# Layer norms, a Mamba block and gated channel mixing over batch pairs

A Trainium2 kernel in raw Bass, and a series of changes to it. Each change is traced through the code, then its result is given.

The kernel handles two batch rows per body and pipelines three stages: body `w` runs the front of pair `w`, the scan of pair `w - 1` and the back of pair `w - 2`, each body walking 32 steps `n`. Bodies 0, 1, `pairs` and `pairs + 1` fill and empty the pipeline with some of the flags `front`, `scan` and `back` off. The tensor engine does transposes, projections and state sums, the vector engine scans and normalizes, the scalar engine evaluates table functions, the pool does products and residual adds, and the sync queue loads `xf` and `xb` and stores `o`. Every engine runs its own instruction stream, and counting semaphores whose target values are computed from `w` and `n` order them. The single buffers `x1` and `o` are reused in each body from 2 on, guarded by `out_made` and `out_stored`.

## The inputs

The reference program's inputs, by name, type and shape:

~~~text
L0_attn_x: float32 [16, 512, 128]
L0_attn_ln_gamma: float32 [128]
L0_attn_ln_beta: float32 [128]
L0_attn_in_proj_w: float32 [512, 128]
L0_attn_conv_w: float32 [256, 4]
L0_attn_conv_b: float32 [256]
L0_attn_x_proj_w: float32 [40, 256]
L0_attn_dt_proj_w: float32 [256, 8]
L0_attn_dt_proj_b: float32 [256]
L0_attn_A_log: float32 [256, 16]
L0_attn_D: float32 [256]
L0_attn_out_proj_w: float32 [128, 256]
L0_ffn_W_r: float32 [128, 128]
L0_ffn_W_k: float32 [128, 128]
L0_ffn_W_v: float32 [128, 128]
L0_ffn_mu_r: float32 [128]
L0_ffn_mu_k: float32 [128]
~~~

## The kernel

This version passes the check below.

~~~python
from contextlib import ExitStack
import concourse.bass as bass
from concourse import mybir
FP32 = mybir.dt.float32
BF16 = mybir.dt.bfloat16
ALU = mybir.AluOpType
ACT = mybir.ActivationFunctionType
EPS = 1e-5
EXP_LN_SET = "natural_log_exp_and_others"
P = 128
L = 512
S = 16
HALVES = 2
TAPS = 4
RANK = 8
TILES = L // P
PT = 2 * TILES
STEPS = 2 * S
LAG = 2
GROUPS = ["outproj1", "front_tr0", "front_tr1", "conv00", "conv01", "conv10", "conv11",
          "z00", "z01", "z10", "z11", "back_tr0", "back_tr1", "key0", "key1", "gate0", "gate1",
          "xproj0", "xproj1", "outproj0", "dt00", "dt01", "dt10", "dt11", "value0", "value1"]
PER_BANK = len(GROUPS) // 2
def bank_of(group):
    return GROUPS.index(group) % 2
def count_of(group, w):
    return w * PER_BANK + (GROUPS.index(group) // 2 + 1)
def wait(engine, semaphore, value):
    if not isinstance(value, int) or value > 0:
        engine.wait_ge(semaphore, value)
def mamba_sandwich(nc, x, ln_gamma, ln_beta, in_proj_w, conv_w, conv_b, x_proj_w, dt_proj_w,
                   dt_proj_b, A_log, D, out_proj_w, W_r, W_k, W_v, mu_r, mu_k, out):
    pairs = x.shape[0] // 2
    x_pairs = x.rearrange("(w b) (j p) d -> w p (b j) d", b=2, p=P)
    out_pairs = out.rearrange("(w b) (j p) d -> w p (b j) d", b=2, p=P)
    ctx = ExitStack()
    with ctx:
        def sb(name, shape, dt=FP32):
            return ctx.enter_context(nc.sbuf_tensor(name, shape, dt))
        def sem(name):
            return ctx.enter_context(nc.semaphore(name))
        in_w = sb("in_w", [P, 4, P])
        conv_taps = sb("conv_taps", [P, HALVES, TAPS])
        conv_bias = sb("conv_bias", [P, HALVES])
        xp_rows = sb("xp_rows", [P, HALVES * P])
        dt_w_rows = sb("dt_w_rows", [P, HALVES, RANK])
        dt_bias = sb("dt_bias", [P, HALVES])
        a_log = sb("a_log", [P, HALVES, S])
        d_skip = sb("d_skip", [P, HALVES])
        out_w = sb("out_w", [P, HALVES * P])
        mix_w = sb("mix_w", [P, 3, P])
        mix_mu = sb("mix_mu", [P, 2])
        gamma_beta = sb("gamma_beta", [P, 2])
        ident = sb("ident", [P, P])
        ident_bf = sb("ident_bf", [P, P], BF16)
        pick = sb("pick", [P, 2 * S], BF16)
        spread = sb("spread", [P, 2 * S, P], BF16)
        eps_col = sb("eps_col", [P, 1])
        one_col = sb("one_col", [P, 1])
        tap_wT = sb("tap_wT", [P, HALVES, TAPS, P])
        z_wT = sb("z_wT", [P, HALVES, P])
        xp_wT = sb("xp_wT", [P, HALVES, P])
        dt_wT = sb("dt_wT", [RANK, HALVES, P])
        neg_a = sb("neg_a", [P, HALVES, S])
        out_wT = sb("out_wT", [P, HALVES, P])
        mix_wT = sb("mix_wT", [P, 3, P])
        one_minus_mu = sb("one_minus_mu", [P, 2])
        mix_now = sb("mix_now", [P, 2, P])
        mix_before = sb("mix_before", [P, 2, P])
        xf = sb("xf", [P, PT, P])
        hn = sb("hn", [P, PT, P])
        tap_w = hn[:].rearrange("p (h k) d -> p h k d", h=HALVES)
        hT = sb("hT", [P, 2, L])
        xc = [sb(f"xc{i}", [P, HALVES, 2, L]) for i in range(2)]
        zs = [sb(f"zs{i}", [P, HALVES, 2, L]) for i in range(2)]
        dt = [sb(f"dt{i}", [P, HALVES, 2, L]) for i in range(2)]
        dtu = [sb(f"dtu{i}", [P, HALVES, 2, L]) for i in range(2)]
        parts = [sb(f"parts{i}", [P, 2, L], BF16) for i in range(2)]
        rest = sb("rest", [P, 2, L])
        dt_low = sb("dt_low", [RANK, 2, L])
        soft = sb("soft", [P, 2, HALVES, L])
        soft_ln = sb("soft_ln", [P, HALVES, L])
        soft_lin = sb("soft_lin", [P, HALVES, L])
        dbu = sb("dbu", [P, 2, HALVES, L])
        h = sb("h", [P, 4, HALVES, L])
        c_sb = sb("c_sb", [P, 4, L])
        prod = sb("prod", [P, 2, HALVES, L])
        xb = sb("xb", [P, PT, P])
        yg = sb("yg", [P, HALVES, L])
        v = sb("v", [P, PT, P])
        x1 = sb("x1", [P, PT, P])
        f = v
        fT = sb("fT", [P, 2, L + 1])
        key = sb("key", [P, 2, L])
        gate = sb("gate", [P, PT, P])
        o = sb("o", [P, PT, P])
        def stat_tiles(name):
            return {k: sb(f"{name}_{k}", [P, PT] + ([6] if k == "bn" else []))
                    for k in ("bn", "sum2", "dif", "m2", "sq", "var", "ln", "rstd", "shift")}
        st_front, st_attn, st_mid, st_out = (stat_tiles(n) for n in ("front", "attn", "mid", "out"))
        r1 = [sb(f"r1_{i}", [P, PT]) for i in range(2)]
        r1_sq = sb("r1_sq", [P, PT])
        var_u = sb("var_u", [P, PT])
        ln_u = sb("ln_u", [P, PT])
        r2 = sb("r2", [P, PT])
        r1_back = sb("r1_back", [P, PT])
        bank = [ctx.enter_context(nc.psum_tensor(f"bank{i}", [P, L], FP32)) for i in range(8)]
        misc, da, y_acc, b_ps, c_ps = bank[0:2], bank[2:4], bank[4:6], bank[6], bank[7]
        weights_in, weights_cleared = sem("weights_in"), sem("weights_cleared")
        ident_made, consts_made, scaled_w = sem("ident_made"), sem("consts_made"), sem("scaled_w")
        w_transposed, w_drained, a_made = sem("w_transposed"), sem("w_drained"), sem("a_made")
        spread_made, mix_made = sem("spread_made"), sem("mix_made")
        filled = [sem("misc_filled0"), sem("misc_filled1")]
        drained = [sem("misc_drained0"), sem("misc_drained1")]
        xf_in, xb_in, out_stored = sem("xf_in"), sem("xb_in"), sem("out_stored")
        front_stat, front_rstd, hn_made = sem("front_stat"), sem("front_rstd"), sem("hn_made")
        silu_made, key_squared, soft_exp, ln_made = sem("silu_made"), sem("key_squared"), sem("soft_exp"), sem("ln_made")
        hi_made, parts_made, soft_made, dtu_made = sem("hi_made"), sem("parts_made"), sem("soft_made"), sem("dtu_made")
        b_spread, c_spread, c_copied = sem("b_spread"), sem("c_spread"), sem("c_copied")
        da_made, dbu_made, scanned = sem("da_made"), sem("dbu_made"), sem("scanned")
        prod_made, y_added = sem("prod_made"), sem("y_added")
        y_taken, y_gated, r1_kept, v_made = sem("y_taken"), sem("y_gated"), sem("r1_kept"), sem("v_made")
        attn_stat, attn_rstd, x1_scaled, x1_made = sem("attn_stat"), sem("attn_rstd"), sem("x1_scaled"), sem("x1_made")
        mid_stat, mid_rstd, f_made = sem("mid_stat"), sem("mid_rstd"), sem("f_made")
        out_stat, out_rstd, o_scaled, out_made = sem("out_stat"), sem("out_rstd"), sem("o_scaled"), sem("out_made")
        front_shift, attn_shift, mid_shift, out_shift = (sem(f"{n}_shift") for n in ("front", "attn", "mid", "out"))
        def bodies(engine, body):
            body(0, 0, front=True, scan=False, back=False)
            body(1, 1, front=True, scan=True, back=False)
            with engine.Fori(2, pairs, 2) as w:
                body(w, 0, front=True, scan=True, back=True)
                body(w + 1, 1, front=True, scan=True, back=True)
            body(pairs, 0, front=False, scan=True, back=True)
            body(pairs + 1, 1, front=False, scan=False, back=True)
        block = ctx.enter_context(nc.Block())
        @block.sync
        def _(sp):
            def load_column(dst, vector):
                sp.dma_start(dst, vector.rearrange("(h p) -> p h", p=P),
                             allow_slow_non_contiguous=True).then_inc(weights_in, 16)
            sp.dma_start(xf[:], x_pairs[0]).then_inc(xf_in, 16)
            sp.dma_start(in_w[:], in_proj_w.rearrange("(c p) d -> p c d", p=P)).then_inc(weights_in, 16)
            sp.dma_start(conv_taps[:], conv_w.rearrange("(h p) k -> p h k", p=P)).then_inc(weights_in, 16)
            load_column(conv_bias[:], conv_b)
            sp.dma_start(dt_w_rows[:], dt_proj_w.rearrange("(h p) r -> p h r", p=P)).then_inc(weights_in, 16)
            load_column(dt_bias[:], dt_proj_b)
            sp.dma_start(a_log[:], A_log.rearrange("(h p) s -> p h s", p=P)).then_inc(weights_in, 16)
            load_column(d_skip[:], D)
            sp.dma_start(out_w[:], out_proj_w).then_inc(weights_in, 16)
            for i, wt in enumerate((W_r, W_k, W_v)):
                sp.dma_start(mix_w[:, i, :], wt).then_inc(weights_in, 16)
            for i, mu in enumerate((mu_r, mu_k)):
                load_column(mix_mu[:, i:i + 1], mu)
            for i, g in enumerate((ln_gamma, ln_beta)):
                load_column(gamma_beta[:, i:i + 1], g)
            sp.wait_ge(weights_cleared, 1)
            sp.dma_start(xp_rows[0:RANK, :], x_proj_w[0:RANK, :]).then_inc(weights_in, 16)
            for i in range(1, 4):
                sp.dma_start(xp_rows[32 * i:32 * i + 2 * S, :],
                             x_proj_w[RANK:RANK + 2 * S, :]).then_inc(weights_in, 16)
            def body(w, par, front, scan, back):
                if front and not (isinstance(w, int) and w >= pairs - 1):
                    sp.wait_ge(hn_made, w + 1)
                    if isinstance(w, int):
                        sp.dma_start(xf[:], x_pairs[w + 1]).then_inc(xf_in, 16)
                    else:
                        sp.dma_start(xf[:], x_next(w + 1)).then_inc(xf_in, 16)
                if scan:
                    wait(sp, x1_made, w - 1)
                    sp.dma_start(xb[:], x_pairs[w - 1]).then_inc(xb_in, 16)
                if back:
                    sp.wait_ge(out_made, w - 1)
                    sp.dma_start(out_pairs[w - 2], o[:]).then_inc(out_stored, 16)
            def x_next(w):
                return x_pairs[w]
            body(0, 0, True, False, False)
            body(1, 1, True, True, False)
            with sp.Fori(2, pairs - 2, 2) as w:
                body(w, 0, True, True, True)
                body(w + 1, 1, True, True, True)
            body(pairs - 2, 0, True, True, True)
            body(pairs - 1, 1, True, True, True)
            body(pairs, 0, False, True, True)
            body(pairs + 1, 1, False, False, True)
            sp.wait_ge(out_stored, 16 * pairs)
        @block.gpsimd
        def _(pool):
            nc.gpsimd.memset(ident[:], 0.0).then_inc(ident_made, 1)
            pool.wait_ge(ident_made, 1)
            nc.gpsimd.affine_select(out=ident[:], in_=ident[:], compare_op=ALU.not_equal, fill=1.0,
                                    base=0, pattern=[[-1, P]], channel_multiplier=1).then_inc(ident_made, 1)
            def body(w, par, front, scan, back):
                for n in range(STEPS):
                    if scan:
                        t = (w - 1) * STEPS + n
                        pool.wait_ge(scanned, 2 * t + 2)
                        pool.wait_ge(c_copied, t + 1)
                        wait(pool, y_added, t - 1)
                        nc.gpsimd.tensor_tensor(
                            prod[:, n % 2], h[:, n % 4],
                            c_sb[:, n % 4].unsqueeze(1).to_broadcast([P, HALVES, L]),
                            ALU.mult).then_inc(prod_made, 1)
                    if n == 3 and back:
                        pool.wait_ge(y_taken, 2 * (w - 2) + 2)
                        nc.gpsimd.tensor_tensor(yg[:], yg[:], zs[par][:, :, 1, :], ALU.mult).then_inc(y_gated, 1)
                    if n == 9 and back:
                        pool.wait_ge(x1_scaled, w - 1)
                        pool.wait_ge(xb_in, 16 * (w - 1))
                        nc.gpsimd.tensor_tensor(x1[:], x1[:], xb[:], ALU.add).then_inc(x1_made, 1)
                    if n == 19 and scan:
                        pool.wait_ge(y_taken, 2 * (w - 1) + 1)
                        nc.gpsimd.tensor_tensor(yg[:], yg[:], zs[1 - par][:, :, 0, :], ALU.mult).then_inc(y_gated, 1)
                    if n in (24, 26) and front:
                        bi = (n - 24) // 2
                        pool.wait_ge(soft_made, 6 * w + 3 * bi + 3)
                        nc.gpsimd.tensor_tensor(dt[par][:, :, bi, :], dt[par][:, :, bi, :], soft[:, bi],
                                                ALU.add).then_inc(dtu_made, 1)
                        pool.wait_ge(dtu_made, 4 * w + 2 * bi + 1)
                        pool.wait_ge(silu_made, 2 * w + 1)
                        nc.gpsimd.tensor_tensor(dtu[par][:, :, bi, :], dt[par][:, :, bi, :],
                                                xc[par][:, :, bi, :], ALU.mult).then_inc(dtu_made, 1)
                    if n == 29 and back:
                        pool.wait_ge(o_scaled, w - 1)
                        nc.gpsimd.tensor_tensor(o[:], o[:], x1[:], ALU.add).then_inc(out_made, 1)
            bodies(pool, body)
        @block.scalar
        def _(act):
            nc.scalar.preload_act_table_set(EXP_LN_SET)
            act.wait_ge(consts_made, 1)
            act.wait_ge(weights_in, 19 * 16)
            nc.scalar.activation(neg_a[:], a_log[:], ACT.Exp).then_inc(a_made, 1)
            def rstd(out_, ln_, var_, semaphore, base):
                nc.scalar.activation(ln_[:], var_[:], ACT.Ln, bias=eps_col[:], scale=1.0 / P).then_inc(semaphore, 1)
                act.wait_ge(semaphore, base + 1)
                nc.scalar.activation(out_[:], ln_[:], ACT.Exp, scale=-0.5).then_inc(semaphore, 1)
            def evacuate(group, w, out_, func, **kw):
                b = bank_of(group)
                act.wait_ge(filled[b], count_of(group, w))
                nc.scalar.activation(out_, misc[b][:], func, **kw).then_inc(drained[b], 1)
            def body(w, par, front, scan, back):
                for n in range(STEPS):
                    if scan:
                        t = (w - 1) * STEPS + n
                        bi, s = n // S, n % S
                        if n % S == 0:
                            act.wait_ge(dtu_made, 4 * (w - 1) + 2 * bi + 1)
                        for half in range(HALVES):
                            wait(act, scanned, 2 * t - 1 + half)
                            nc.scalar.activation(da[half][:], dt[1 - par][:, half, bi, :], ACT.Exp,
                                                 scale=neg_a[:, half, s:s + 1]).then_inc(da_made, 1)
                            if half == 0:
                                act.wait_ge(c_spread, t + 1)
                                wait(act, prod_made, t - 3)
                                nc.scalar.activation(c_sb[:, n % 4], c_ps[:], ACT.Copy).then_inc(c_copied, 1)
                    if n == 1 and front:
                        act.wait_ge(front_stat, 6 * w + 4)
                        rstd(r1[par], st_front["ln"], st_front["var"], front_rstd, 4 * w)
                    if n == 3 and front:
                        act.wait_ge(front_stat, 6 * w + 6)
                        rstd(r2, ln_u, var_u, front_rstd, 4 * w + 2)
                    if n == 6 and front:
                        for bi in range(2):
                            evacuate(f"front_tr{bi}", w, hT[:, bi, :], ACT.Identity,
                                     bias=gamma_beta[:, 1:2], scale=gamma_beta[:, 0:1])
                    if n == 7 and back:
                        act.wait_ge(attn_stat, 4 * (w - 1))
                        rstd(st_attn["rstd"], st_attn["ln"], st_attn["var"], attn_rstd, 2 * (w - 2))
                    if 8 <= n < 12 and front:
                        bi, half = (n - 8) // 2, (n - 8) % 2
                        if n == 8:
                            wait(act, y_taken, 2 * (w - 1))
                        evacuate(f"conv{bi}{half}", w, xc[par][:, half, bi, :], ACT.Identity,
                                 bias=conv_bias[:, half:half + 1])
                    if n == 11 and back:
                        act.wait_ge(mid_stat, 4 * (w - 1))
                        rstd(st_mid["rstd"], st_mid["ln"], st_mid["var"], mid_rstd, 2 * (w - 2))
                    if n in (12, 13) and front:
                        bi = n - 12
                        if bi == 0:
                            wait(act, y_gated, 2 * (w - 1))
                        for half in range(HALVES):
                            evacuate(f"z{bi}{half}", w, zs[par][:, half, bi, :], ACT.Identity)
                    if n == 14 and back:
                        for bi in range(2):
                            evacuate(f"back_tr{bi}", w, fT[:, bi, 1:L + 1], ACT.Identity)
                    if n == 16 and back:
                        for bi in range(2):
                            evacuate(f"key{bi}", w, key[:, bi, :], ACT.Relu)
                    if n == 18:
                        if back:
                            act.wait_ge(drained[bank_of("key1")], count_of("key1", w))
                            act.wait_ge(drained[bank_of("key0")], count_of("key0", w))
                            nc.scalar.activation(key[:], key[:], ACT.Square).then_inc(key_squared, 1)
                        if front:
                            for b in range(2):
                                act.wait_ge(drained[b], count_of(("z10", "z11")[b ^ bank_of("z10")], w))
                            nc.scalar.activation(xc[par][:], xc[par][:], ACT.Silu).then_inc(silu_made, 1)
                            nc.scalar.activation(zs[par][:], zs[par][:], ACT.Silu).then_inc(silu_made, 1)
                        if back:
                            for bi in range(2):
                                evacuate(f"gate{bi}", w, gate[:, bi * TILES:(bi + 1) * TILES, :], ACT.Sigmoid)
                        nc.scalar.preload_act_table_set(EXP_LN_SET)
                    if n == 20 and front:
                        for bi in range(2):
                            g = f"xproj{bi}"
                            act.wait_ge(filled[bank_of(g)], count_of(g, w))
                            nc.scalar.activation(dt_low[:, bi, :], misc[bank_of(g)][0:RANK, :], ACT.Copy)
                            nc.scalar.activation(parts[par][:, bi, :], misc[bank_of(g)][:],
                                                 ACT.Copy).then_inc(hi_made, 1)
                    if n in (22, 24) and front:
                        bi = (n - 22) // 2
                        for half in range(HALVES):
                            g = f"dt{bi}{half}"
                            b = bank_of(g)
                            act.wait_ge(filled[b], count_of(g, w))
                            nc.scalar.activation(soft[:, bi, half], misc[b][:], ACT.Abs,
                                                 bias=dt_bias[:, half:half + 1])
                            nc.scalar.activation(dt[par][:, half, bi, :], misc[b][:], ACT.Relu,
                                                 bias=dt_bias[:, half:half + 1]).then_inc(drained[b], 1)
                        act.wait_ge(drained[b], count_of(g, w))
                        nc.scalar.activation(soft[:, bi], soft[:, bi], ACT.Exp, scale=-1.0).then_inc(soft_exp, 1)
                        act.wait_ge(soft_exp, 2 * w + bi + 1)
                        wait(act, soft_made, 6 * w + 3 * bi)
                        nc.scalar.activation(soft_ln[:], soft[:, bi], ACT.Ln, bias=one_col[:]).then_inc(ln_made, 1)
                    if n == 27 and back:
                        act.wait_ge(out_stat, 4 * (w - 1))
                        rstd(st_out["rstd"], st_out["ln"], st_out["var"], out_rstd, 2 * (w - 2))
            bodies(act, body)
        @block.vector
        def _(dve):
            nc.vector.memset(xp_rows[:], 0.0).then_inc(weights_cleared, 1)
            nc.vector.memset(eps_col[:], EPS)
            nc.vector.memset(one_col[:], 1.0)
            nc.vector.memset(fT[:, :, 0:1], 0.0).then_inc(consts_made, 1)
            dve.wait_ge(ident_made, 2)
            nc.vector.tensor_copy(ident_bf[:], ident[:]).then_inc(spread_made, 1)
            dve.wait_ge(spread_made, 1)
            nc.vector.tensor_tensor(pick[:], ident_bf[:, 32:64], ident_bf[:, 64:96], ALU.add).then_inc(spread_made, 1)
            dve.wait_ge(spread_made, 2)
            nc.vector.tensor_tensor(pick[:], pick[:], ident_bf[:, 96:128], ALU.add).then_inc(spread_made, 1)
            dve.wait_ge(spread_made, 3)
            nc.vector.tensor_copy(spread[:], pick[:].unsqueeze(2).to_broadcast([P, 2 * S, P])).then_inc(spread_made, 1)
            dve.wait_ge(weights_in, 19 * 16)
            for half in range(HALVES):
                for k in range(TAPS):
                    nc.vector.tensor_scalar(tap_w[:, half, k], in_w[:, half, :], conv_taps[:, half, k:k + 1],
                                            None, ALU.mult).then_inc(scaled_w, 1)
            nc.vector.tensor_scalar(one_minus_mu[:], mix_mu[:], -1.0, 1.0, ALU.mult, ALU.add).then_inc(scaled_w, 1)
            dve.wait_ge(a_made, 1)
            nc.vector.tensor_scalar(neg_a[:], neg_a[:], -1.0, None, ALU.mult).then_inc(a_made, 1)
            dve.wait_ge(w_transposed, 1)
            nc.vector.tensor_copy(tap_wT[:, 0], bank[0][:].rearrange("p (k d) -> p k d", d=P))
            nc.vector.tensor_copy(tap_wT[:, 1], bank[1][:].rearrange("p (k d) -> p k d", d=P))
            nc.vector.tensor_copy(z_wT[:], bank[2][:, 0:2 * P].rearrange("p (k d) -> p k d", d=P))
            nc.vector.tensor_copy(xp_wT[:], bank[2][:, 2 * P:].rearrange("p (k d) -> p k d", d=P))
            nc.vector.tensor_copy(out_wT[:], bank[3][:, 0:2 * P].rearrange("p (k d) -> p k d", d=P))
            nc.vector.tensor_copy(dt_wT[:], bank[3][0:RANK, 2 * P:].rearrange("p (k d) -> p k d", d=P))
            nc.vector.tensor_copy(mix_wT[:], bank[4][:, 0:3 * P].rearrange("p (k d) -> p k d", d=P)).then_inc(w_drained, 1)
            dve.wait_ge(w_drained, 1)
            for i in range(2):
                nc.vector.tensor_scalar(mix_now[:, i], mix_wT[:, i], mix_mu[:, i:i + 1], None, ALU.mult)
                nc.vector.tensor_scalar(mix_before[:, i], mix_wT[:, i], one_minus_mu[:, i:i + 1], None,
                                        ALU.mult).then_inc(mix_made, 1)
            def statistics(src, st, semaphore, base):
                for j in range(PT):
                    last = nc.vector.bn_stats(st["bn"][:, j, :], src[:, j, :])
                last.then_inc(semaphore, 1)
                dve.wait_ge(semaphore, base + 1)
                bn = st["bn"]
                nc.vector.tensor_tensor(st["dif"][:], bn[:, :, 1], bn[:, :, 4], ALU.subtract)
                nc.vector.tensor_tensor(st["sum2"][:], bn[:, :, 1], bn[:, :, 4], ALU.add)
                nc.vector.tensor_tensor(st["m2"][:], bn[:, :, 2], bn[:, :, 5], ALU.add).then_inc(semaphore, 1)
                dve.wait_ge(semaphore, base + 2)
                nc.vector.tensor_tensor(st["sq"][:], st["dif"][:], st["dif"][:], ALU.mult).then_inc(semaphore, 1)
                dve.wait_ge(semaphore, base + 3)
                nc.vector.scalar_tensor_tensor(out=st["var"][:], in0=st["sq"][:], scalar=P / 4.0, in1=st["m2"][:],
                                               op0=ALU.mult, op1=ALU.add).then_inc(semaphore, 1)
            def shift_of(st, scale, semaphore):
                nc.vector.scalar_tensor_tensor(out=st["shift"][:], in0=st["sum2"][:], scalar=-0.5, in1=scale[:],
                                               op0=ALU.mult, op1=ALU.mult).then_inc(semaphore, 1)
            def normalize(dst, src, scale, st):
                for j in range(PT):
                    last = nc.vector.tensor_scalar(dst[:, j, :], src[:, j, :], scale[:, j:j + 1],
                                                   st["shift"][:, j:j + 1], ALU.mult, ALU.add)
                return last
            def make_dbu(w, par, n):
                t = (w - 1) * STEPS + n
                bi = n // S
                dve.wait_ge(b_spread, t + 1)
                if n % S == 0:
                    dve.wait_ge(dtu_made, 4 * (w - 1) + 2 * bi + 2)
                wait(dve, scanned, 2 * t - 2)
                nc.vector.tensor_tensor(dbu[:, n % 2], dtu[1 - par][:, :, bi, :],
                                        b_ps[:].unsqueeze(1).to_broadcast([P, HALVES, L]),
                                        ALU.mult).then_inc(dbu_made, 1)
            def take_y(e, bi, parity, previous):
                dve.wait_ge(y_added, e * STEPS + (bi + 1) * S)
                wait(dve, filled[bank_of(previous[0])], count_of(*previous))
                for half in range(HALVES):
                    last = nc.vector.scalar_tensor_tensor(
                        out=yg[:, half], in0=xc[parity][:, half, bi, :], scalar=d_skip[:, half:half + 1],
                        in1=y_acc[half][:], op0=ALU.mult, op1=ALU.add)
                last.then_inc(y_taken, 1)
            def take_v(group, w, bi):
                b = bank_of(group)
                dve.wait_ge(filled[b], count_of(group, w))
                dve.wait_ge(filled[bank_of("back_tr1")], count_of("back_tr1", w - 1 if bi else w))
                for j in range(TILES):
                    jj = bi * TILES + j
                    last = nc.vector.scalar_tensor_tensor(
                        out=v[:, jj, :], in0=xb[:, jj, :], scalar=r1_back[:, jj:jj + 1],
                        in1=misc[b][:, j * P:(j + 1) * P], op0=ALU.mult, op1=ALU.add)
                last.then_inc(drained[b], 1)
            def body(w, par, front, scan, back):
                for n in range(STEPS):
                    if scan:
                        t = (w - 1) * STEPS + n
                        if n + 1 < STEPS:
                            make_dbu(w, par, n + 1)
                        elif front:
                            make_dbu(w + 1, 1 - par, 0)
                        wait(dve, prod_made, t - 3)
                        dve.wait_ge(dbu_made, t + 1)
                        for half in range(HALVES):
                            dve.wait_ge(da_made, 2 * t + half + 1)
                            nc.vector.tensor_tensor_scan(h[:, n % 4, half], da[half][:], dbu[:, n % 2, half], 0.0,
                                                         ALU.mult, ALU.add).then_inc(scanned, 1)
                    if n == 0 and front:
                        dve.wait_ge(xf_in, 16 * (w + 1))
                        statistics(xf, st_front, front_stat, 6 * w)
                    if n == 2 and back:
                        take_y(w - 2, 1, par, ("outproj0", w - 1))
                    if n == 2 and front:
                        dve.wait_ge(front_rstd, 4 * w + 2)
                        nc.vector.tensor_tensor(r1_sq[:], r1[par][:], r1[par][:], ALU.mult).then_inc(front_stat, 1)
                        dve.wait_ge(front_stat, 6 * w + 5)
                        nc.vector.tensor_tensor(var_u[:], r1_sq[:], st_front["var"][:], ALU.mult).then_inc(front_stat, 1)
                    if n == 4 and front:
                        dve.wait_ge(front_rstd, 4 * w + 4)
                        nc.vector.tensor_tensor(st_front["rstd"][:], r1[par][:], r2[:], ALU.mult).then_inc(front_shift, 1)
                        dve.wait_ge(front_shift, 2 * w + 1)
                        shift_of(st_front, st_front["rstd"], front_shift)
                        dve.wait_ge(front_shift, 2 * w + 2)
                        normalize(hn, xf, st_front["rstd"], st_front).then_inc(hn_made, 1)
                    if n == 5 and back:
                        take_v("outproj1", w, 1)
                    if n == 6 and back:
                        dve.wait_ge(drained[bank_of("outproj1")], count_of("outproj1", w))
                        statistics(v, st_attn, attn_stat, 4 * (w - 2))
                    if n == 8 and back:
                        dve.wait_ge(attn_rstd, 2 * (w - 1))
                        shift_of(st_attn, st_attn["rstd"], attn_shift)
                        dve.wait_ge(attn_shift, w - 1)
                        dve.wait_ge(out_made, w - 2)
                        normalize(x1, v, st_attn["rstd"], st_attn).then_inc(x1_scaled, 1)
                    if n == 10 and back:
                        dve.wait_ge(x1_made, w - 1)
                        statistics(x1, st_mid, mid_stat, 4 * (w - 2))
                    if n == 12 and back:
                        dve.wait_ge(mid_rstd, 2 * (w - 1))
                        shift_of(st_mid, st_mid["rstd"], mid_shift)
                        dve.wait_ge(mid_shift, w - 1)
                        normalize(f, x1, st_mid["rstd"], st_mid).then_inc(f_made, 1)
                    if n == 18 and scan:
                        take_y(w - 1, 0, 1 - par, ("outproj1", w))
                    if n == 20 and scan:
                        nc.vector.tensor_copy(r1_back[:], r1[1 - par][:]).then_inc(r1_kept, 1)
                    if n == 21 and front:
                        for bi in range(2):
                            g = f"xproj{bi}"
                            b = bank_of(g)
                            pt = parts[par][:, bi, :]
                            dve.wait_ge(hi_made, 2 * w + bi + 1)
                            nc.vector.tensor_tensor(rest[64:P, bi], misc[b][64:P, :], pt[64:P], ALU.subtract).then_inc(drained[b], 1)
                            dve.wait_ge(drained[b], count_of(g, w))
                            nc.vector.tensor_copy(pt[64:P], rest[64:P, bi]).then_inc(parts_made, 1)
                            dve.wait_ge(parts_made, 4 * w + 2 * bi + 1)
                            nc.vector.tensor_tensor(pt[96:P], rest[96:P, bi], pt[96:P], ALU.subtract).then_inc(parts_made, 1)
                    if n == 21 and scan:
                        dve.wait_ge(r1_kept, w)
                        dve.wait_ge(xb_in, 16 * w)
                        take_v("outproj0", w, 0)
                    if n in (23, 25) and front:
                        bi = (n - 23) // 2
                        dve.wait_ge(ln_made, 2 * w + bi + 1)
                        wait(dve, soft_made, 6 * w + 3 * bi)
                        nc.vector.tensor_scalar(soft_lin[:], soft[:, bi], 1.0, -1.0, ALU.add, ALU.add).then_inc(soft_made, 1)
                        dve.wait_ge(soft_made, 6 * w + 3 * bi + 1)
                        nc.vector.tensor_tensor(soft_ln[:], soft_ln[:], soft_lin[:], ALU.subtract).then_inc(soft_made, 1)
                        dve.wait_ge(soft_made, 6 * w + 3 * bi + 2)
                        nc.vector.scalar_tensor_tensor(out=soft[:, bi], in0=soft_ln[:], scalar=0.0,
                                                       in1=soft[:, bi], op0=ALU.min, op1=ALU.add).then_inc(soft_made, 1)
                    if n == 25 and back:
                        dve.wait_ge(out_stored, 16 * (w - 2))
                        for bi in range(2):
                            g = f"value{bi}"
                            b = bank_of(g)
                            dve.wait_ge(filled[b], count_of(g, w))
                            nc.vector.tensor_tensor(o[:, bi * TILES:(bi + 1) * TILES, :],
                                                    gate[:, bi * TILES:(bi + 1) * TILES, :],
                                                    misc[b][:].rearrange("p (j d) -> p j d", d=P),
                                                    ALU.mult).then_inc(drained[b], 1)
                        for bi in range(2):
                            g = f"value{bi}"
                            dve.wait_ge(drained[bank_of(g)], count_of(g, w))
                        statistics(o, st_out, out_stat, 4 * (w - 2))
                    if n == 28 and back:
                        dve.wait_ge(out_rstd, 2 * (w - 1))
                        shift_of(st_out, st_out["rstd"], out_shift)
                        dve.wait_ge(out_shift, w - 1)
                        normalize(o, o, st_out["rstd"], st_out).then_inc(o_scaled, 1)
                if front and not scan:
                    make_dbu(w + 1, 1 - par, 0)
            bodies(dve, body)
        @block.tensor
        def _(pe):
            pe.wait_ge(ident_made, 2)
            pe.wait_ge(weights_in, 19 * 16)
            pe.wait_ge(scaled_w, HALVES * TAPS + 1)
            tr = lambda dst, src: nc.tensor.transpose(dst, src, ident[:])
            for half in range(HALVES):
                cols = slice(half * P, (half + 1) * P)
                for k in range(TAPS):
                    tr(bank[half][:, k * P:(k + 1) * P], tap_w[:, half, k])
                tr(bank[2][:, cols], in_w[:, 2 + half, :])
                tr(bank[2][:, 2 * P + half * P:2 * P + (half + 1) * P], xp_rows[:, cols])
                tr(bank[3][:, cols], out_w[:, cols])
                tr(bank[3][0:RANK, 2 * P + half * P:2 * P + (half + 1) * P], dt_w_rows[:, half, :])
            for i in range(3):
                last = tr(bank[4][:, i * P:(i + 1) * P], mix_w[:, i, :])
            last.then_inc(w_transposed, 1)
            pe.wait_ge(w_drained, 1)
            pe.wait_ge(mix_made, 2)
            pe.wait_ge(spread_made, 4)
            pe.wait_ge(consts_made, 1)
            def bank_free(group, w):
                b = bank_of(group)
                wait(pe, drained[b], count_of(group, w) - 1)
                return misc[b]
            def done(group, last):
                last.then_inc(filled[bank_of(group)], 1)
            def skip(groups, w):
                for g in groups:
                    bank_free(g, w)
                    pe.sem_inc(filled[bank_of(g)], 1)
                    pe.sem_inc(drained[bank_of(g)], 1)
            def evacuated(group, w):
                pe.wait_ge(drained[bank_of(group)], count_of(group, w))
            def spread_b(w, par, n):
                t = (w - 1) * STEPS + n
                bi, s = n // S, n % S
                if s == 0:
                    pe.wait_ge(parts_made, 4 * (w - 1) + 2 * bi + 2)
                wait(pe, dbu_made, t)
                nc.tensor.matmul(b_ps[:], spread[:, s, :], parts[1 - par][:, bi, :],
                                 start=True, stop=True).then_inc(b_spread, 1)
            def spread_c(w, par, n):
                t = (w - 1) * STEPS + n
                bi, s = n // S, n % S
                wait(pe, c_copied, t)
                nc.tensor.matmul(c_ps[:], spread[:, S + s, :], parts[1 - par][:, bi, :],
                                 start=True, stop=True).then_inc(c_spread, 1)
            def add_states(w, n):
                t = (w - 1) * STEPS + n
                s = n % S
                if s == 0:
                    wait(pe, y_taken, 2 * (w - 1) + n // S)
                pe.wait_ge(prod_made, t + 1)
                for half in range(HALVES):
                    last = nc.tensor.matmul(y_acc[half][:], ident[:], prod[:, n % 2, half],
                                            start=(s == 0), stop=(s == S - 1))
                last.then_inc(y_added, 1)
            def transposes(group, w, src, bi):
                dst = bank_free(group, w)
                for j in range(TILES):
                    last = nc.tensor.transpose(dst[:, j * P:(j + 1) * P], src[:, bi * TILES + j, :], ident[:])
                done(group, last)
            def out_project(group, w):
                dst = bank_free(group, w)
                for j in range(TILES):
                    for half in range(HALVES):
                        last = nc.tensor.matmul(dst[:, j * P:(j + 1) * P], yg[:, half, j * P:(j + 1) * P],
                                                out_wT[:, half, :], start=(half == 0), stop=(half == HALVES - 1))
                done(group, last)
            def body(w, par, front, scan, back):
                for n in range(STEPS):
                    if scan:
                        if n + 2 < STEPS:
                            spread_b(w, par, n + 2)
                        elif front:
                            spread_b(w + 1, 1 - par, n + 2 - STEPS)
                        if n + 1 < STEPS:
                            spread_c(w, par, n + 1)
                        elif front:
                            spread_c(w + 1, 1 - par, 0)
                        if n >= LAG:
                            add_states(w, n - LAG)
                    if n < LAG and back:
                        add_states(w - 1, n - LAG + STEPS)
                    if n == 4:
                        if back:
                            pe.wait_ge(y_gated, 2 * (w - 1))
                            out_project("outproj1", w)
                        else:
                            skip(["outproj1"], w)
                    if n == 5:
                        if front:
                            pe.wait_ge(hn_made, w + 1)
                            for bi in range(2):
                                transposes(f"front_tr{bi}", w, hn, bi)
                        else:
                            skip(["front_tr0", "front_tr1"], w)
                    if 7 <= n < 11 and front:
                        bi, half = (n - 7) // 2, (n - 7) % 2
                        g = f"conv{bi}{half}"
                        if half == 0:
                            evacuated(f"front_tr{bi}", w)
                        dst = bank_free(g, w)
                        for back_by in range(TAPS):
                            last = nc.tensor.matmul(dst[:, back_by:L], tap_wT[:, half, TAPS - 1 - back_by],
                                                    hT[:, bi, 0:L - back_by], start=(back_by == 0),
                                                    stop=(back_by == TAPS - 1))
                        done(g, last)
                    if n in (11, 12) and front:
                        bi = n - 11
                        for half in range(HALVES):
                            g = f"z{bi}{half}"
                            done(g, nc.tensor.matmul(bank_free(g, w)[:], z_wT[:, half], hT[:, bi, :],
                                                     start=True, stop=True))
                    if n == 12 and not front:
                        skip([f"{a}{bi}{half}" for a in ("conv", "z") for bi in range(2) for half in range(2)], w)
                    if n == 13:
                        if back:
                            pe.wait_ge(f_made, w - 1)
                            for bi in range(2):
                                transposes(f"back_tr{bi}", w, f, bi)
                        else:
                            skip(["back_tr0", "back_tr1"], w)
                    if n == 15:
                        if back:
                            for bi in range(2):
                                g = f"key{bi}"
                                evacuated(f"back_tr{bi}", w)
                                dst = bank_free(g, w)
                                nc.tensor.matmul(dst[:], mix_now[:, 1], fT[:, bi, 1:L + 1], start=True, stop=False)
                                done(g, nc.tensor.matmul(dst[:], mix_before[:, 1], fT[:, bi, 0:L],
                                                         start=False, stop=True))
                        else:
                            skip(["key0", "key1"], w)
                    if n == 16:
                        if back:
                            for bi in range(2):
                                g = f"gate{bi}"
                                dst = bank_free(g, w)
                                for j in range(TILES):
                                    nc.tensor.matmul(dst[:, j * P:(j + 1) * P], fT[:, bi, j * P + 1:(j + 1) * P + 1],
                                                     mix_now[:, 0], start=True, stop=False)
                                    last = nc.tensor.matmul(dst[:, j * P:(j + 1) * P], fT[:, bi, j * P:(j + 1) * P],
                                                            mix_before[:, 0], start=False, stop=True)
                                done(g, last)
                        else:
                            skip(["gate0", "gate1"], w)
                    if n == 19:
                        if front:
                            pe.wait_ge(silu_made, 2 * w + 1)
                            for bi in range(2):
                                g = f"xproj{bi}"
                                dst = bank_free(g, w)
                                for half in range(HALVES):
                                    last = nc.tensor.matmul(dst[:], xp_wT[:, half], xc[par][:, half, bi, :],
                                                            start=(half == 0), stop=(half == HALVES - 1))
                                done(g, last)
                        else:
                            skip(["xproj0", "xproj1"], w)
                    if n == 20:
                        if scan:
                            pe.wait_ge(y_gated, 2 * (w - 1) + 1)
                            out_project("outproj0", w)
                        else:
                            skip(["outproj0"], w)
                    if n in (21, 23):
                        bi = (n - 21) // 2
                        if front:
                            pe.wait_ge(hi_made, 2 * w + bi + 1)
                            for half in range(HALVES):
                                g = f"dt{bi}{half}"
                                done(g, nc.tensor.matmul(bank_free(g, w)[:], dt_wT[:, half], dt_low[:, bi, :],
                                                         start=True, stop=True))
                        else:
                            skip([f"dt{bi}0", f"dt{bi}1"], w)
                    if n == 24:
                        if back:
                            pe.wait_ge(key_squared, w - 1)
                            for bi in range(2):
                                g = f"value{bi}"
                                dst = bank_free(g, w)
                                for j in range(TILES):
                                    last = nc.tensor.matmul(dst[:, j * P:(j + 1) * P], key[:, bi, j * P:(j + 1) * P],
                                                            mix_wT[:, 2], start=True, stop=True)
                                done(g, last)
                        else:
                            skip(["value0", "value1"], w)
                if front and not scan:
                    spread_b(w + 1, 1 - par, 0)
                    spread_c(w + 1, 1 - par, 0)
                    spread_b(w + 1, 1 - par, 1)
            bodies(pe, body)
_INS = ["L0_attn_x", "L0_attn_ln_gamma", "L0_attn_ln_beta", "L0_attn_in_proj_w", "L0_attn_conv_w",
        "L0_attn_conv_b", "L0_attn_x_proj_w", "L0_attn_dt_proj_w", "L0_attn_dt_proj_b", "L0_attn_A_log",
        "L0_attn_D", "L0_attn_out_proj_w", "L0_ffn_W_r", "L0_ffn_W_k", "L0_ffn_W_v", "L0_ffn_mu_r",
        "L0_ffn_mu_k"]
def kernel(**inputs):
    import numpy as np
    import concourse.bacc as bacc
    from concourse import mybir as _mybir
    from concourse.bass_utils import run_bass_kernel_spmd
    nc = bacc.Bacc("TRN2", target_bir_lowering=False, num_devices=1)
    arrays, args = {}, []
    for name in _INS:
        a = np.ascontiguousarray(inputs[name])
        arrays[f"in_{name}"] = a
        args.append(nc.dram_tensor(f"in_{name}", a.shape, _mybir.dt.from_np(a.dtype), kind="ExternalInput").ap())
    shape = inputs["L0_attn_x"].shape
    args.append(nc.dram_tensor("out", shape, _mybir.dt.float32, kind="ExternalOutput").ap())
    mamba_sandwich(nc, *args)
    r = run_bass_kernel_spmd(nc, [arrays], core_ids=[0])
    return r.results[0]["out"]
~~~

## The check

Each version is built for the chip and then run in the instruction-level simulator with its race detector on. The run must end, and the outputs must be finite and agree with the reference within bounds. A version can fail by a data race (a PSUM bank conflict among them), a semaphore race, a deadlock, NaN or inf, wrong values, a read of memory that it has not written, or a refusal by the build. The simulator fills memory that was never written with NaN and refuses most reads of bytes that still belong to an earlier tile.

## Change 1, to the kernel above

~~~diff
--- before.py
+++ after.py
@@ -139,6 +139,7 @@
                 sp.dma_start(dst, vector.rearrange("(h p) -> p h", p=P),
                              allow_slow_non_contiguous=True).then_inc(weights_in, 16)
             sp.dma_start(xf[:], x_pairs[0]).then_inc(xf_in, 16)
+            sp.sem_inc(out_stored, 16)
             sp.dma_start(in_w[:], in_proj_w.rearrange("(c p) d -> p c d", p=P)).then_inc(weights_in, 16)
             sp.dma_start(conv_taps[:], conv_w.rearrange("(h p) k -> p h k", p=P)).then_inc(weights_in, 16)
             load_column(conv_bias[:], conv_b)
@@ -161,18 +162,13 @@
             def body(w, par, front, scan, back):
                 if front and not (isinstance(w, int) and w >= pairs - 1):
                     sp.wait_ge(hn_made, w + 1)
-                    if isinstance(w, int):
-                        sp.dma_start(xf[:], x_pairs[w + 1]).then_inc(xf_in, 16)
-                    else:
-                        sp.dma_start(xf[:], x_next(w + 1)).then_inc(xf_in, 16)
+                    sp.dma_start(xf[:], x_pairs[w + 1]).then_inc(xf_in, 16)
                 if scan:
                     wait(sp, x1_made, w - 1)
                     sp.dma_start(xb[:], x_pairs[w - 1]).then_inc(xb_in, 16)
                 if back:
-                    sp.wait_ge(out_made, w - 1)
+                    sp.wait_ge(out_made, w)
                     sp.dma_start(out_pairs[w - 2], o[:]).then_inc(out_stored, 16)
-            def x_next(w):
-                return x_pairs[w]
             body(0, 0, True, False, False)
             body(1, 1, True, True, False)
             with sp.Fori(2, pairs - 2, 2) as w:
@@ -189,6 +185,7 @@
             pool.wait_ge(ident_made, 1)
             nc.gpsimd.affine_select(out=ident[:], in_=ident[:], compare_op=ALU.not_equal, fill=1.0,
                                     base=0, pattern=[[-1, P]], channel_multiplier=1).then_inc(ident_made, 1)
+            pool.sem_inc(out_made, 1)
             def body(w, par, front, scan, back):
                 for n in range(STEPS):
                     if scan:
@@ -451,7 +448,7 @@
                         dve.wait_ge(attn_rstd, 2 * (w - 1))
                         shift_of(st_attn, st_attn["rstd"], attn_shift)
                         dve.wait_ge(attn_shift, w - 1)
-                        dve.wait_ge(out_made, w - 2)
+                        dve.wait_ge(out_made, w - 1)
                         normalize(x1, v, st_attn["rstd"], st_attn).then_inc(x1_scaled, 1)
                     if n == 10 and back:
                         dve.wait_ge(x1_made, w - 1)
@@ -491,7 +488,7 @@
                         nc.vector.scalar_tensor_tensor(out=soft[:, bi], in0=soft_ln[:], scalar=0.0,
                                                        in1=soft[:, bi], op0=ALU.min, op1=ALU.add).then_inc(soft_made, 1)
                     if n == 25 and back:
-                        dve.wait_ge(out_stored, 16 * (w - 2))
+                        dve.wait_ge(out_stored, 16 * (w - 1))
                         for bi in range(2):
                             g = f"value{bi}"
                             b = bank_of(g)
~~~

The change starts `out_stored` at 16 and `out_made` at 1, raises the waits on them inside the bodies by one step, and folds `x_next` into a direct index. Two things are to be checked: whether each raised wait names the same store or add as before, and whether the final `sp.wait_ge(out_stored, 16 * pairs)` covers the last store to `out`.

The pool adds into `o` once in each body from 2 on, so with the initial 1 `out_made` stands at `w` after body `w`. `sp.wait_ge(out_made, w)` names body `w`'s own add, and `dve.wait_ge(out_made, w - 1)` names the add of body `w - 1`, which reads the old `x1`. On `out_stored`, the initial 16 plus the `w - 2` stores of bodies 2 to `w - 1` give `16 * (w - 1)`, the value asked for at `n == 25`. Each raised wait names the same event as before.

Bodies with `back` set run from 2 to `pairs + 1`, which makes `pairs` stores, and `out_stored` ends at `16 + 16 * pairs`. The final `sp.wait_ge(out_stored, 16 * pairs)` is met by the initial 16 and `pairs - 1` stores. The vector engine's highest request, in body `pairs + 1`, is `16 * pairs` as well.

The sync queue thus passes its last wait while the store of `out_pairs[pairs - 1]` may still be writing `out`. The program ends with that store's increment unordered.

Verdict: it fails with a semaphore race.

Result: the version failed with a semaphore race.

~~~text
SemaphoreRace: The program ends on core 0 but no engine of the core is ordered after these semaphore increments. Wait for each on core 0 before the program ends (a plain Pool drain also waits for Pool's own DMAs):
  semaphore $116 out_stored: SP (I-141) (incremented it to 144)
~~~

## Change 2, to the kernel above

~~~diff
--- before.py
+++ after.py
@@ -139,6 +139,7 @@
                 sp.dma_start(dst, vector.rearrange("(h p) -> p h", p=P),
                              allow_slow_non_contiguous=True).then_inc(weights_in, 16)
             sp.dma_start(xf[:], x_pairs[0]).then_inc(xf_in, 16)
+            sp.sem_inc(out_stored, 16)
             sp.dma_start(in_w[:], in_proj_w.rearrange("(c p) d -> p c d", p=P)).then_inc(weights_in, 16)
             sp.dma_start(conv_taps[:], conv_w.rearrange("(h p) k -> p h k", p=P)).then_inc(weights_in, 16)
             load_column(conv_bias[:], conv_b)
@@ -161,18 +162,13 @@
             def body(w, par, front, scan, back):
                 if front and not (isinstance(w, int) and w >= pairs - 1):
                     sp.wait_ge(hn_made, w + 1)
-                    if isinstance(w, int):
-                        sp.dma_start(xf[:], x_pairs[w + 1]).then_inc(xf_in, 16)
-                    else:
-                        sp.dma_start(xf[:], x_next(w + 1)).then_inc(xf_in, 16)
+                    sp.dma_start(xf[:], x_pairs[w + 1]).then_inc(xf_in, 16)
                 if scan:
                     wait(sp, x1_made, w - 1)
                     sp.dma_start(xb[:], x_pairs[w - 1]).then_inc(xb_in, 16)
                 if back:
-                    sp.wait_ge(out_made, w - 1)
+                    sp.wait_ge(out_made, w)
                     sp.dma_start(out_pairs[w - 2], o[:]).then_inc(out_stored, 16)
-            def x_next(w):
-                return x_pairs[w]
             body(0, 0, True, False, False)
             body(1, 1, True, True, False)
             with sp.Fori(2, pairs - 2, 2) as w:
@@ -182,13 +178,14 @@
             body(pairs - 1, 1, True, True, True)
             body(pairs, 0, False, True, True)
             body(pairs + 1, 1, False, False, True)
-            sp.wait_ge(out_stored, 16 * pairs)
+            sp.wait_ge(out_stored, 16 * (pairs + 1))
         @block.gpsimd
         def _(pool):
             nc.gpsimd.memset(ident[:], 0.0).then_inc(ident_made, 1)
             pool.wait_ge(ident_made, 1)
             nc.gpsimd.affine_select(out=ident[:], in_=ident[:], compare_op=ALU.not_equal, fill=1.0,
                                     base=0, pattern=[[-1, P]], channel_multiplier=1).then_inc(ident_made, 1)
+            pool.sem_inc(out_made, 1)
             def body(w, par, front, scan, back):
                 for n in range(STEPS):
                     if scan:
@@ -491,7 +488,7 @@
                         nc.vector.scalar_tensor_tensor(out=soft[:, bi], in0=soft_ln[:], scalar=0.0,
                                                        in1=soft[:, bi], op0=ALU.min, op1=ALU.add).then_inc(soft_made, 1)
                     if n == 25 and back:
-                        dve.wait_ge(out_stored, 16 * (w - 2))
+                        dve.wait_ge(out_stored, 16 * (w - 1))
                         for bi in range(2):
                             g = f"value{bi}"
                             b = bank_of(g)
~~~

The change starts `out_stored` at 16 and `out_made` at 1, raises the waits on `out_stored` and the sync queue's wait on `out_made` to match, and drops `x_next`. Two things are to be checked: whether the vector engine's `normalize` into `x1` comes after the pool's last read of the previous `x1`, and whether the final wait on `out_stored` covers every store.

At `n == 8` of body `w` the vector engine still asks for `out_made` at `w - 2`. From body 3 on, with the initial 1, that counts `w - 3` adds, so it does not name the add of body `w - 1`, which reads `x1` at `n == 29`. Earlier, at `n == 2`, `take_y(w - 2, 1, par, ("outproj0", w - 1))` waits for `y_added` at `(w - 2) * 32 + 32`. The tensor engine gives that count after `pe.wait_ge(prod_made, t + 1)` with `t = (w - 2) * 32 + 31`, the pool's product at step 31 of body `w - 1`, behind the add. The Trainium skill ("GPSIMD Engine Reference") states that each Q7 core finishes its share before starting the next instruction and that completion needs all eight cores. The read of `x1` is therefore over for every `w` from 3 to `pairs + 1`; body 2 has no earlier `x1`.

The pool's add in body `w` takes `out_made` to `w`, so the sync queue's raised wait names that add. The `16 * (w - 1)` asked for at `n == 25` is the initial 16 and the `w - 2` stores of bodies 2 to `w - 1`. In all, `out_stored` receives 16 from `sp.sem_inc(out_stored, 16)` and 16 from each of `pairs` stores. The sum is `16 * (pairs + 1)`, exactly the final wait, which passes only after the last store.

Verdict: it passes the check.

Result: the version passed the check.

## Change 3, to the kernel above

~~~diff
--- before.py
+++ after.py
@@ -139,6 +139,7 @@
                 sp.dma_start(dst, vector.rearrange("(h p) -> p h", p=P),
                              allow_slow_non_contiguous=True).then_inc(weights_in, 16)
             sp.dma_start(xf[:], x_pairs[0]).then_inc(xf_in, 16)
+            sp.sem_inc(out_stored, 16)
             sp.dma_start(in_w[:], in_proj_w.rearrange("(c p) d -> p c d", p=P)).then_inc(weights_in, 16)
             sp.dma_start(conv_taps[:], conv_w.rearrange("(h p) k -> p h k", p=P)).then_inc(weights_in, 16)
             load_column(conv_bias[:], conv_b)
~~~

The change adds one increment of `out_stored` by 16 on the sync queue, just after the first load of `xf`, and leaves every wait as it was. Two things are to be checked: whether the final `sp.wait_ge(out_stored, 16 * pairs)` covers the last store, and whether the wait on `out_stored` at `n == 25` keeps `o` unwritten until the previous pair's store has read it.

`out_stored` now receives the initial 16 and 16 from each of `pairs` stores, `16 * (pairs + 1)` in all. The final wait for `16 * pairs` is met after `pairs - 1` stores, so the last store is uncovered. That fault lies at the end of the program.

At `n == 25` the vector engine asks for `16 * (w - 2)`, now the initial 16 plus `w - 3` stores; the store of body `w - 1` is not among them. Up to body `pairs` another line helps: `dve.wait_ge(xb_in, 16 * w)` at `n == 21` names a load queued behind that store, both over 128 partitions and all 16 engines. The Trainium skill ("DMA: Bandwidth & Descriptors") states that on one queue of one engine a completed later descriptor means the earlier one has finished reading.

Body `pairs + 1` has `scan` false and skips that wait. Its `16 * (pairs - 1)` is met by the initial 16 and the stores through body `pairs - 1`, and the multiply by `gate` may write `o` while the store of `out_pairs[pairs - 2]` reads it. This write precedes the last store, so it is met first.

Verdict: it fails with a data race.

Result: the version failed with a data race.

~~~text
RaceCondition: Single-core race (core 0)
WRITE(o) without proper synchronization with prior op READ(o) that updates out_stored to 128, but this WRITE only waited on out_stored >= 112. The prior op is SDMA packets on HWDGE queue of SP (qSPDynamicHW) engines 0,1,2,3,4,5,6,7,8,9,10,11,12,13,14,15 (#41 on engine 0).
Prior Instruction I-139 :  SP DMACopy wait:S[out_made]>=7 out=[dt.float32@out_set+786432:[[128, 128], [16384, 8], [1, 128]]] in=[dt.float32@o_set:[[1024, 128], [128, 8], [1, 128]]] queue=qSPDynamicHW mode=Copy oob_is_err=True cce_op=AluOpType.bypass single_packet=False ant_dge_precooked=True  update:S[out_stored]+=16
[cut]
~~~
